# A change to a kernel

A Trainium2 kernel in raw Bass. Each change is traced through the code before it is run; then its result is given, and at the end why.

## The inputs

From the reference program:

~~~python
kernel_name = 'mk_conv_preact_d4_conv_nchw8_r4_adc212'
~~~

The reference program's inputs, by name, type and shape:

~~~text
x: float32 [2, 8, 256, 256]
L0_conv_w1: float32 [8, 256, 1024]
L0_conv_b1: float32 [8, 1024]
L0_conv_w2: float32 [8, 1024, 256]
L0_conv_b2: float32 [8, 256]
L1_conv_weight: float32 [8, 8, 3, 3]
L1_conv_bias: float32 [8]
L2_conv_w1: float32 [8, 256, 1024]
L2_conv_b1: float32 [8, 1024]
L2_conv_w2: float32 [8, 1024, 256]
L2_conv_b2: float32 [8, 256]
L3_conv_w1: float32 [8, 256, 1024]
L3_conv_b1: float32 [8, 1024]
L3_conv_w2: float32 [8, 1024, 256]
L3_conv_b2: float32 [8, 256]
~~~

## The kernel

This version passes the check below. Parts that the changes do not touch are left out, as marked.

~~~python
from contextlib import ExitStack
import concourse.bass as bass
import concourse.mybir as mybir
F32 = mybir.dt.float32
F32R = mybir.dt.float32r
ALU = mybir.AluOpType
ACT = mybir.ActivationFunctionType
AX = mybir.AxisListType
B, C, N, D, H = 2, 8, 256, 256, 1024
PART = 128
DC = D // PART
NC = N // PART
TOK = B * N
HT = H // PART
NPAIR = C // 2
LAYERS = 3
EXPERTS = LAYERS * C
BCOLS = C * HT + C * DC
GN_EPS = 1e-5
RING = 4
GROUPS = 2
SPAN = PART // GROUPS
KS = 3
ROWS = PART // C
OUTR = ROWS - (KS - 1)
NBLK = -(-D // OUTR)
DP = OUTR * (NBLK - 1) + ROWS
NP = N + 2
TILES = -(-NBLK // 2)
CRING = 4
BANKS = 3
BOTH = tuple(range(B))
HALVED = (C - 1, C)
PASSES = [(E, bs) for E in range(EXPERTS) for bs in (((0,), (1,)) if E in HALVED else (BOTH,))]
UNITS = HT * len(PASSES)
def pass_of(E, b):
    return next(p for p, (e, bs) in enumerate(PASSES) if e == E and b in bs)
def first_pass(E):
    return pass_of(E, 0)
def last_pass(E):
    return pass_of(E, B - 1)
def unit(p, t):
    return HT * p + t
def halved(p):
    return len(PASSES[p][1]) == 1
def width(p):
    return N * len(PASSES[p][1])
SPLITS = [(p, b) for p, (E, bs) in enumerate(PASSES) for b in bs]
def split_no(p, b):
    return SPLITS.index((p, b))
def evicted_by(p):
    return DC * (p + 1)
PA, PB, PC, PD = (pass_of(E, b) for E in HALVED for b in range(B))
def split_steps():
    at = {}
    for p, b in SPLITS[2:]:
        if p == PD:
            at[unit(PC, 7)] = (p, b)
        elif p != PC:
            at[unit(p - 1, 2 + 2 * b)] = (p, b)
    return at
def weight_steps():
    at = {}
    for E in range(1, EXPERTS):
        p = first_pass(E) - 1
        steps = [unit(p, t) for t in range(HT)]
        if E in (C, C + 1):
            steps = [unit(p - 1 + i, t) for i in range(2) for t in (1, 3, 5, 7)]
        for k, u in enumerate(steps):
            at.setdefault(u, []).append((E, k))
    return at
SPLIT_AT = split_steps()
WEIGHTS_AT = weight_steps()
LAST = dict(evict=0, sums=1, aggregate=1, mean=3, eps=5, scale=6)
FIRST = dict(sums=13, aggregate=13, mean=14, eps=15, scale=16, split=17)
def usual(p):
    return dict(sums=unit(p, 0), aggregate=unit(p, 1), mean=unit(p, 3), variance=unit(p, 5), eps=unit(p, 6),
                scale=unit(p, 7))
JOBS = [
# ... lines 80 to 100 left out
NJOBS = len(JOBS)
CONV_JOBS = {b: [J for J, (e, bs, of, _) in enumerate(JOBS) if of == 0 and b in bs] for b in range(B)}
LAST_CONV_JOB = {b: max(CONV_JOBS[b]) for b in range(B)}
LAST_JOB = LAST_CONV_JOB[B - 1]
FIRST_JOB = LAST_JOB + 1
def jobs_at(stage, u):
    return [J for J, job in enumerate(JOBS) if job[3].get(stage) == u]
def job_of(E, b):
    f, e = divmod(E, C)
    of = (-1, 0.5, 1)[f]
    return next(J for J, job in enumerate(JOBS) if job[2] == of and job[0] == e - e % 2 and b in job[1])
def weighed(J):
    return sum(len(job[1]) for job in JOBS[:J])
def rows_back(k):
    d, end = OUTR * k, min(OUTR * (k + 1), D)
    j = 1
    parts = []
    while d < end:
        n = min(end, (d // SPAN + 1) * SPAN) - d
        parts.append((j, n, d // PART, d % PART // SPAN, d % SPAN))
        d, j = d + n, j + n
    return parts
PIECES_BACK = sum(len(rows_back(k)) for k in range(NBLK))
def blocks(q):
    b, i = divmod(q, TILES)
    return b, slice(2 * i, min(2 * i + 2, NBLK))
def tile_width(q):
    b, own = blocks(q)
    return own.stop - own.start
def build(nc, x, w1, b1, w2, b2, cw, cb, out):
    x1_dram = nc.dram_tensor("x1_scratch", (C, DP, TOK), F32, kind="Internal").ap()
    with ExitStack() as ctx:
        def sb(name, shape, dt=F32, where=ctx):
            return where.enter_context(nc.sbuf_tensor(name, shape, dt))
        def bank(name):
            return ctx.enter_context(nc.psum_tensor(name, [PART, 512], F32))
        def sem(name):
            return ctx.enter_context(nc.semaphore(name))
        XT = sb("XT", [PART, DC, B, C, N])
        W1raw = sb("W1raw", [PART, DC, H])
        W2raw = sb("W2raw", [PART, HT, D])
        W1h = sb("W1h", [PART, 2, DC, H], F32R)
        W1l = sb("W1l", [PART, 2, DC, H], F32R)
        W2h = sb("W2h", [PART, 2, HT, D], F32R)
        W2l = sb("W2l", [PART, 2, HT, D], F32R)
        Xh = sb("Xh", [PART, 2, DC, B, N], F32R)
        with ExitStack() as use:
            XN = sb("XN", [PART, 2, DC, B, N], F32, use)
        Xl = sb("Xl", [PART, 2, DC, B, N], F32R)
        ident = sb("ident", [PART, PART])
        ones_mean = sb("ones_mean", [PART, PART])
        half = sb("half", [PART, B])
        gelu_table = sb("gelu_table", [PART, B])
        bias1_rows = sb("bias1_rows", [C * HT, LAYERS, PART])
# ... lines 155 to 158 left out
        BN = sb("BN", [PART, 2, B, 2, 6])
        MV = sb("MV", [PART, B, 2])
        NEG = sb("NEG", [PART, B])
        DM = sb("DM", [PART, B])
        Q = sb("Q", [PART, B])
        VE = sb("VE", [PART, B])
        RS = sb("RS", [PART, B])
        ST = sb("ST", [PART, NJOBS, 2, 2 * B])
        CST = sb("CST", [PART, 2 * B])
        group = sb("group", [PART, NPAIR])
        of_group = sb("of_group", [PART, NPAIR, 2])
        conv_bias = sb("conv_bias", [PART, C])
        conv_mean = sb("conv_mean", [PART, 1])
        BAND = sb("BAND", [PART, KS, ROWS, C], F32R)
        with ExitStack() as use:
            conv_rep = sb("conv_rep", [PART, C, KS * KS], F32, use)
            conv_out = sb("conv_out", [PART, C * KS * KS], F32, use)
            conv_abs = sb("conv_abs", [PART, C * KS * KS], F32, use)
            conv_sum = sb("conv_sum", [PART, 1], F32, use)
            conv_neg = sb("conv_neg", [PART, C, KS * KS], F32, use)
            conv_sign = sb("conv_sign", [PART, C, KS * KS], F32, use)
            member = sb("member", [PART, NPAIR, 2, ROWS], F32, use)
            diag = sb("diag", [PART, KS, C, ROWS], F32, use)
            mask = sb("mask", [PART, KS, ROWS], F32, use)
            band_tap = sb("band_tap", [PART, KS, ROWS, C], F32, use)
            band_sum = sb("band_sum", [PART, ROWS, C], F32, use)
        with ExitStack() as use:
            CN = sb("CN", [PART, CRING, 2, NP], F32, use)
        Cl = sb("Cl", [PART, CRING, 2, NP], F32R)
        Ch = sb("Ch", [PART, CRING, 2, NP], F32R)
        with ExitStack() as use:
            NAT = sb("NAT", [PART, NPAIR, B, 2, NC, D], F32, use)
        with ExitStack() as use:
            XFIN = sb("XFIN", [PART, 2, DC, B, N], F32, use)
            OUTT = sb("OUTT", [PART, B, NC, D], F32, use)
        XC = sb("XC", [PART, B, NBLK, NP])
        with ExitStack() as use:
            HR = sb("HR", [PART, RING, TOK], F32, use)
        Hl = sb("Hl", [PART, RING, TOK], F32R)
        Hh = sb("Hh", [PART, RING, TOK], F32R)
        G1 = [bank(f"G1_{i}") for i in range(2)]
        ACC = [[bank(f"ACC_{i}_{m}") for m in range(DC)] for i in range(2)]
        STAT = bank("STAT")
        TR = bank("TR")
        ROT = [ACC[1][0], ACC[1][1], ACC[0][0], ACC[0][1]]
        x_first = [sem(f"x_first{i}") for i in range(2 * B)]
        x_in = [sem(f"x_in{g}") for g in range(1, NPAIR)]
        w1_in, w2_in, bias_in, conv_in = sem("w1_in"), sem("w2_in"), sem("bias_in"), sem("conv_in")
# ... lines 207 to 209 left out
        bn_done, mv_done, mean_mm, dm_done = sem("bn_done"), sem("mv_done"), sem("mean_mm"), sem("dm_done")
        q_done, var_mm, ve_done, rs_done, st_done = (sem("q_done"), sem("var_mm"), sem("ve_done"), sem("rs_done"),
                                                     sem("st_done"))
        whi, wlo = sem("whi"), sem("wlo")
        xn_done, xhi, xlo = sem("xn_done"), sem("xhi"), sem("xlo")
        g1_done, gelu_done, hhi, hlo, g2_done = (sem("g1_done"), sem("gelu_done"), sem("hhi"), sem("hlo"),
                                                 sem("g2_done"))
# ... lines 217 to 222 left out
        cn_done, chi, clo, conv_mm, cadded = (sem("cn_done"), sem("chi"), sem("clo"), sem("conv_mm"), sem("cadded"))
# ... lines 224 to 227 left out
        block = ctx.enter_context(nc.Block())
        def wait(eng, s, value):
            if value > 0:
                eng.wait_ge(s, value)
        def acc(p, m):
            return ACC[p % 2][m][:, 0:width(p)]
        def conv_bank(q):
            return (ACC[PC % 2] + [TR])[q % BANKS]
        def w1_loaded(E):
            return 16 * min(E + 1, C) + 16 * GROUPS * max(E + 1 - C, 0)
        def w2_columns(w, E):
            return w.rearrange("p t (c g i) -> p (t c) g i", c=DC, g=GROUPS)
        def w2_stored(w, E):
            if E < C:
                return w2_columns(w, E)
            return w.rearrange("p t (c i g) -> p (t c) g i", c=DC, g=GROUPS)
        def bank_of(i):
            return ROT[i] if i < 4 else ROT[i % 2] if i < 8 else TR
        def evacuated(i):
            return (in_evac_dve, i // 2 - 2) if i % 2 == 0 else (in_evac_act, i // 2 + 3)
        def same_slot(p):
            E, bs = PASSES[p]
            return [pass_of(E - 2, b) for b in bs] if E >= 2 else []
        @block.sync
        def _(sp):
            def load_x(g):
                for b in range(B):
                    sp.dma_start(NAT[:, g, b], x[b, 2 * g:2 * g + 2].rearrange("e (c p) d -> p e c d", p=PART)
                                 ).then_inc(x_in[g - 1], 16)
            def load_w1(E):
                f, e = divmod(E, C)
                wait(sp, wlo, 8 * E - 4)
                if f == 0:
                    sp.dma_start(W1raw[:], w1[f][e].rearrange("(c p) h -> p c h", p=PART)).then_inc(w1_in, 16)
                    return
                for g in range(GROUPS):
                    sp.dma_start(W1raw[g:PART:GROUPS], w1[f][e].rearrange("(c g i) h -> g i c h", g=GROUPS, i=SPAN)[g]
                                 ).then_inc(w1_in, 16)
            def load_w2(E):
                f, e = divmod(E, C)
                wait(sp, wlo, 8 * E)
                sp.dma_start(W2raw[:], w2[f][e].rearrange("(t p) d -> p t d", p=PART)).then_inc(w2_in, 16)
            for i in range(2 * B):
                e, b = divmod(i, B)
                sp.dma_start(NAT[:, 0, b, e], x[b, e].rearrange("(c p) d -> p c d", p=PART)).then_inc(x_first[i], 16)
            load_w1(0)
            for f in range(LAYERS):
                sp.dma_start(bias1_rows[:, f, :], b1[f].rearrange("e (t p) -> (e t) p", p=PART)).then_inc(bias_in, 16)
                sp.dma_start(bias2_rows[C * DC * f:C * DC * (f + 1)], b2[f].rearrange("e (c p) -> (e c) p", p=PART)
                             ).then_inc(bias_in, 16)
# ... lines 278 to 280 left out
            for i in range(C):
                sp.dma_start(conv_rep[i:PART:C], cw[:, i].rearrange("o a b -> o (a b)").unsqueeze(0)
                             .broadcast_to([ROWS, C, KS * KS])).then_inc(conv_in, 16)
            sp.dma_start(conv_out[:], cw.rearrange("o i a b -> o (i a b)").unsqueeze(0)
                         .broadcast_to([ROWS, C, C * KS * KS])).then_inc(conv_in, 16)
            sp.dma_start(conv_bias[:], cb.unsqueeze(0).broadcast_to([PART, C])).then_inc(conv_in, 16)
            load_x(2)
            load_w2(1)
            load_x(3)
            def store_x1(e, bs, done):
                sp.wait_ge(evicted, evicted_by(pass_of(e, bs[-1])))
                cols = slice(bs[0] * N, (bs[-1] + 1) * N)
                rows = x1_dram[e, :, cols].rearrange("r (b n) -> r b n", n=N)
                for i, b in enumerate(bs):
                    sp.dma_start(rows[1:D + 1, i].rearrange("(c p) n -> p c n", p=PART), XT[:, :, b, e]
                                 ).then_inc(done, 16)
                    sp.dma_start(rows[D + 1:DP, i], XT[PART - 1:PART, DC - 1, b, e].unsqueeze(1)
                                 .broadcast_to([1, DP - D - 1, N])).then_inc(done, 16)
                sp.dma_start(rows[0:1], XT[0:1, 0, bs[0]:bs[-1] + 1, e]).then_inc(done, 16)
            def load_xc(e, bs, stored, value, done):
                if e == 0:
                    sp.wait_ge(in_tr, B * C)
                sp.wait_ge(stored, value)
                for b in bs:
                    first = x1_dram[e, 0:ROWS, b * N:(b + 1) * N]
                    windows = bass.AP(tensor=first.tensor, offset=first.offset,
                                      ap=[[TOK, ROWS], [OUTR * TOK, NBLK], [1, N]])
                    sp.dma_start(XC[e:PART:C, b, :, 1:N + 1], windows).then_inc(done, 16)
            def give_back(q):
                b, own = blocks(q)
                sp.wait_ge(cadded, q + 1)
                for k in range(own.start, own.stop):
                    for j, n, c, g, i in rows_back(k):
                        sp.dma_start(XT[GROUPS * i + g:GROUPS * (i + n):GROUPS, c, b].rearrange("p o n -> p (o n)"),
                                     XC[j * C:(j + n) * C, b, k, 1:N + 1]).then_inc(x2_in[b], 16)
            for E in range(2, C + 1):
                if E >= 3:
                    store_x1(E - 3, BOTH, x1_out)
                load_w1(E)
                if E >= 3:
                    load_xc(E - 3, BOTH, x1_out, 80 * (E - 2), xc_in)
                load_w2(E)
            store_x1(C - 2, BOTH, x1_out)
            load_xc(C - 2, BOTH, x1_out, 80 * (C - 1), xc_in)
            for b in range(B):
                store_x1(C - 1, (b,), x1_last[b])
                load_xc(C - 1, (b,), x1_last[b], 48, xc_last[b])
            for q in range(TILES):
                give_back(q)
            load_w1(C + 1)
            load_w2(C + 1)
            for q in range(TILES, B * TILES):
                give_back(q)
            for E in range(C + 2, 2 * C):
                load_w1(E)
                load_w2(E)
            def store_out(e, b, n):
                sp.wait_ge(out_evac, 2 * n - 1 + b)
                sp.dma_start(out[b, e].rearrange("(c p) d -> p c d", p=PART), OUTT[:, b]).then_inc(out_st[b], 16)
            for e in range(C):
                load_w1(2 * C + e)
# ... lines 342 to 349 left out
            for b in range(B):
                sp.wait_ge(out_st[b], 16 * C)
        @block.gpsimd
        def _(pool):
            nc.gpsimd.memset(ident[:], 0.0).then_inc(diag_zero, 1)
            nc.gpsimd.memset(ones_mean[:], 1.0 / PART).then_inc(consts, 1)
            nc.gpsimd.memset(half[:], -0.5).then_inc(consts, 1)
            nc.gpsimd.memset(diag[:], 0.0).then_inc(diag_zero, 1)
            nc.gpsimd.memset(member[:], 0.0).then_inc(diag_zero, 1)
            pool.wait_ge(diag_zero, 1)
            nc.gpsimd.affine_select(out=ident[:], in_=ident[:], compare_op=ALU.not_equal, fill=1.0, base=0,
# ... lines 361 to 369 left out
            def rstd(J):
                bs = JOBS[J][1]
                own = slice(bs[0], bs[-1] + 1)
                pool.wait_ge(ve_done, J + 1)
                nc.gpsimd.tensor_tensor(RS[:, own], VE[:, own], half[:, own], ALU.pow).then_inc(rs_done, 1)
            def double_edges(b):
                pool.wait_ge(xc_in, 16 * B * (C - 1))
                pool.wait_ge(xc_last[b], 16)
                nc.gpsimd.tensor_copy(XC[:, b, :, 0:1], XC[:, b, :, 1:2]).then_inc(pads, 1)
                nc.gpsimd.tensor_copy(XC[:, b, :, NP - 1:NP], XC[:, b, :, N:N + 1]).then_inc(pads, 1)
                pool.wait_ge(pads, 2 + 2 * b)
            def normalise_tile(q):
                b, own = blocks(q)
                if q == 0:
                    pool.wait_ge(prep, 5 + KS + KS * (KS + 2))
                wait(pool, conv_mm, q - CRING + 1)
                nc.gpsimd.tensor_scalar(CN[:, q % CRING, 0:tile_width(q)], XC[:, b, own], CST[:, b:b + 1],
                                        CST[:, B + b:B + b + 1], ALU.mult, ALU.add).then_inc(cn_done, 1)
# ... lines 388 to 396 left out
        def _(act):
            def x_evac(i):
                e, b = divmod(i, B)
                act.wait_ge(in_tr, i + 1)
                if i < 4:
                    act.wait_ge(bn_done, i + 1)
                src = bank_of(i)
                nc.scalar.activation(XT[:, :, b, e], src[:].rearrange("p (c n) -> p c n", c=DC), ACT.Copy
                                     ).then_inc(in_evac_act, 1)
            def w_hi(E, k):
                par, free = E % 2, HT * (last_pass(E - 2) + 1) if E >= 2 else 0
                if k < 4:
                    act.wait_ge(w1_in, w1_loaded(E))
                    wait(act, g1_done, free)
                    c, hh = divmod(k, 2)
                    at = slice(hh * 512, hh * 512 + 512)
                    dst, src = W1h[:, par, c, at], W1raw[:, c, at]
                else:
                    act.wait_ge(w2_in, 16 * (E + 1))
                    wait(act, g2_done, free)
                    at = slice(2 * (k - 4), 2 * (k - 4) + 2)
                    dst, src = w2_stored(W2h[:, par, at], E), w2_columns(W2raw[:, at], E)
                nc.scalar.activation(dst, src, ACT.Copy).then_inc(whi, 1)
            def x_hi(p, b):
                par = PASSES[p][0] % 2
                act.wait_ge(xn_done, split_no(p, b) + 1)
                nc.scalar.activation(Xh[:, par, :, b], XN[:, par, :, b], ACT.Copy).then_inc(xhi, 1)
            def gelu(u):
                p, t = divmod(u, HT)
                E, n = PASSES[p][0], width(p)
                f, e = divmod(E, C)
                act.wait_ge(g1_done, u + 1)
                wait(act, g2_done, u - RING + 1)
                act_of_layer = ACT.Gelu if f == LAYERS - 1 else ACT.Gelu_apprx_tanh
                col = HT * e + t
                nc.scalar.activation(HR[:, u % RING, 0:n], G1[u % 2][:, 0:n], act_of_layer,
                                     bias=BT1[:, f, col:col + 1]).then_inc(gelu_done, 1)
                act.wait_ge(gelu_done, u + 1)
                nc.scalar.activation(Hh[:, u % RING, 0:n], HR[:, u % RING, 0:n], ACT.Copy
                                     ).then_inc(hhi, 1)
            def conv_high(q):
                w = tile_width(q)
                act.wait_ge(cn_done, q + 1)
                nc.scalar.activation(Ch[:, q % CRING, 0:w], CN[:, q % CRING, 0:w], ACT.Copy).then_inc(chi, 1)
            def out_evac_step(E, b, src=TR):
                n = E - 2 * C
                act.wait_ge(out_tr, 2 * n + b + 1)
                wait(act, out_st[b], 16 * n)
                nc.scalar.activation(OUTT[:, b].rearrange("p r (c g i) -> p (r c) g i", c=DC, g=GROUPS),
                                     src[:].rearrange("p (a i g) -> p a g i", i=SPAN, g=GROUPS), ACT.Copy
                                     ).then_inc(out_evac, 1)
            act.wait_ge(consts, 2)
            nc.scalar.activation(gelu_table[:], half[:], ACT.Gelu_apprx_tanh)
            for i in range(4):
# ... lines 451 to 455 left out
            for k in range(4, 8):
                w_hi(0, k)
            act.wait_ge(bias_t, 1 + LAYERS)
            for u in range(UNITS):
                p, t = divmod(u, HT)
                E = PASSES[p][0]
# ... lines 462 to 478 left out
                out_evac_step(EXPERTS - 1, b, (TR, G1[0])[b])
        @block.vector
        def _(dve):
            def x_evac(i):
                e, b = divmod(i, B)
                dve.wait_ge(in_tr, i + 1)
                nc.vector.tensor_copy(XT[:, :, b, e], bank_of(i)[:].rearrange("p (c n) -> p c n", c=DC)
                                      ).then_inc(in_evac_dve, 1)
            def sums(J, channels=(0, 1)):
                e, bs, of, steps = JOBS[J]
                for b in bs:
                    for i in channels:
                        if of == 0:
                            dve.wait_ge(evicted, evicted_by(pass_of(e + i, b)))
                        elif of == 0.5:
                            dve.wait_ge(x2_in[b], 16 * PIECES_BACK)
                        elif of == 1:
                            dve.wait_ge(evicted, evicted_by(pass_of(C + e + i, b)))
                        nc.vector.bn_stats(BN[:, J % 2, b, i], XT[:, :, b, e + i]).then_inc(bn_done, 1)
                if of == 0.5:
                    dve.wait_ge(bn_done, 2 * (weighed(J) + len(bs)))
                    for i in channels:
                        at = BN[:, J % 2, bs[0]:bs[-1] + 1, i, 1:5:3]
                        nc.vector.tensor_scalar(at, at, conv_bias[:, e + i:e + i + 1], None, ALU.add
                                                ).then_inc(mean_fixed, 1)
            def aggregate(J):
                bs = JOBS[J][1]
                dve.wait_ge(bn_done, 2 * (weighed(J) + len(bs)))
                if JOBS[J][2] == 0.5:
                    dve.wait_ge(mean_fixed, 2 * (J - FIRST_JOB + 1))
                for b in bs:
                    nc.vector.bn_aggr(MV[:, b], BN[:, J % 2, b].rearrange("p i s -> p (i s)")).then_inc(mv_done, 1)
            def deviate(J):
                bs = JOBS[J][1]
                own = slice(bs[0], bs[-1] + 1)
                dve.wait_ge(mean_mm, J + 1)
                nc.vector.tensor_scalar(NEG[:, own], STAT[:, own], -1.0, None, ALU.mult)
                nc.vector.tensor_tensor(DM[:, own], MV[:, own, 0], STAT[:, own], ALU.subtract).then_inc(dm_done, 1)
                dve.wait_ge(dm_done, J + 1)
                for b in bs:
                    nc.vector.scalar_tensor_tensor(Q[:, b:b + 1], DM[:, b:b + 1], DM[:, b:b + 1], MV[:, b, 1:2],
                                                   ALU.mult, ALU.add).then_inc(q_done, 1)
            def add_eps(J):
                bs = JOBS[J][1]
                dve.wait_ge(var_mm, J + 1)
                nc.vector.tensor_scalar(VE[:, bs[0]:bs[-1] + 1], STAT[:, B + bs[0]:B + bs[-1] + 1], GN_EPS, None,
                                        ALU.add).then_inc(ve_done, 1)
            def scale_shift(J):
                e, bs, of, _ = JOBS[J]
                own, shift = slice(bs[0], bs[-1] + 1), slice(B + bs[0], B + bs[-1] + 1)
                dve.wait_ge(rs_done, J + 1)
                for i in range(2):
                    nc.vector.tensor_copy(ST[:, J, i, own], RS[:, own])
                    bias = conv_bias[:, e + i:e + i + 1] if of == 0.5 else 0.0
                    ins = nc.vector.scalar_tensor_tensor(ST[:, J, i, shift], NEG[:, own], bias, RS[:, own],
                                                         ALU.add, ALU.mult)
                ins.then_inc(st_done, 1)
            def w_lo(E, k):
                par = E % 2
                dve.wait_ge(whi, 8 * E + k + 1)
                if k < 4:
                    c, hh = divmod(k, 2)
                    at = slice(hh * 512, hh * 512 + 512)
                    dst, src, high = W1l[:, par, c, at], W1raw[:, c, at], W1h[:, par, c, at]
                else:
                    at = slice(2 * (k - 4), 2 * (k - 4) + 2)
                    dst, high = w2_stored(W2l[:, par, at], E), w2_stored(W2h[:, par, at], E)
                    src = w2_columns(W2raw[:, at], E)
                nc.vector.tensor_tensor(dst, src, high.bitcast(F32), ALU.subtract).then_inc(wlo, 1)
            def norm(p, b):
                E = PASSES[p][0]
                par, J = E % 2, job_of(E, b)
                dve.wait_ge(st_done, J + 1)
                if E >= 2:
                    dve.wait_ge(g1_done, HT * (pass_of(E - 2, b) + 1))
                nc.vector.tensor_scalar(XN[:, par, :, b], XT[:, :, b, E % C], ST[:, J, E % 2, b:b + 1],
                                        ST[:, J, E % 2, B + b:B + b + 1], ALU.mult, ALU.add).then_inc(xn_done, 1)
            def x_lo(p, b):
                par = PASSES[p][0] % 2
                dve.wait_ge(xhi, split_no(p, b) + 1)
                nc.vector.tensor_tensor(Xl[:, par, :, b], XN[:, par, :, b],
                                        Xh[:, par, :, b].bitcast(F32), ALU.subtract).then_inc(xlo, 1)
            def h_lo(u):
                n = width(u // HT)
                dve.wait_ge(hhi, u + 1)
                nc.vector.tensor_tensor(Hl[:, u % RING, 0:n], HR[:, u % RING, 0:n],
                                        Hh[:, u % RING, 0:n].bitcast(F32), ALU.subtract).then_inc(hlo, 1)
            def evict(p, bs=None):
                E, bs = PASSES[p][0], bs or PASSES[p][1]
                f, e = divmod(E, C)
                dve.wait_ge(g2_done, HT * (p + 1))
                if f == LAYERS - 1:
                    wait(dve, out_tr, 2 * (E - 2 * C) - 2)
                own = slice(bs[0], bs[-1] + 1)
                cols = slice(0, width(p)) if len(bs) == len(PASSES[p][1]) else slice(bs[0] * N, (bs[-1] + 1) * N)
                for m in range(DC):
                    at = XT[:, m, own, e]
                    dst = XFIN[:, E % 2, m, own] if f == LAYERS - 1 else at
                    nc.vector.scalar_tensor_tensor(dst, acc(p, m)[:, cols].rearrange("p (b n) -> p b n", n=N),
                                                   BT2[:, f, e, m:m + 1], at, ALU.add, ALU.add).then_inc(evicted, 1)
            def to_partitions(b):
                dve.wait_ge(st_done, LAST_CONV_JOB[b] + 1)
                for g, J in enumerate(CONV_JOBS[b]):
                    nc.vector.tensor_scalar(of_group[:, g, :], ST[:, J, 0, b:2 * B:B], group[:, g:g + 1], None, ALU.mult
                                            ).then_inc(cst_done, 1) if g == NPAIR - 1 else (
                        nc.vector.tensor_scalar(of_group[:, g, :], ST[:, J, 0, b:2 * B:B], group[:, g:g + 1], None,
                                                ALU.mult))
                dve.wait_ge(cst_done, 2 * b + 1)
                nc.vector.tensor_reduce(CST[:, b:2 * B:B], of_group[:].rearrange("p g s -> p s g"), AX.X, ALU.add
                                        ).then_inc(cst_done, 1)
            def signs_and_means():
                dve.wait_ge(conv_in, 16 * (C + 2))
                dve.wait_ge(consts, 4 + KS)
                nc.vector.tensor_scalar(conv_neg[:], conv_rep[:], 0.0, None, ALU.is_lt).then_inc(prep, 1)
                nc.vector.scalar_tensor_tensor(conv_abs[:], conv_out[:], -1.0, conv_out[:], ALU.mult, ALU.max,
                                               accum_out=conv_sum[:]).then_inc(prep, 1)
                for kw in range(KS):
                    nc.vector.tensor_reduce(mask[:, kw], diag[:, kw].rearrange("p c j -> p j c"), AX.X, ALU.add
                                            ).then_inc(prep, 1)
                nc.vector.tensor_reduce(group[:], member[:].rearrange("p g i j -> p g (i j)"), AX.X, ALU.add
                                        ).then_inc(prep, 1)
                dve.wait_ge(prep, 3 + KS)
                nc.vector.scalar_tensor_tensor(conv_sign[:], conv_rep[:], 0.0, conv_neg[:], ALU.is_gt, ALU.subtract
                                               ).then_inc(prep, 1)
                nc.vector.tensor_scalar(conv_mean[:], conv_sum[:], 1.0 / (C * KS * KS), None, ALU.mult
                                        ).then_inc(prep, 1)
            def bias_of_next():
                at = BT2[:, 1]
                nc.vector.tensor_tensor(at, at, conv_bias[:].unsqueeze(2).broadcast_to([PART, C, DC]), ALU.add)
            def band(kh):
                before = 5 + KS + kh * (KS + 2)
                dve.wait_ge(prep, before)
                sign = conv_sign[:].rearrange("p o (a b) -> p a b o", a=KS)
                for kw in range(KS):
                    nc.vector.tensor_tensor(band_tap[:, kw],
                                            sign[:, kh, kw:kw + 1].broadcast_to([PART, ROWS, C]),
                                            mask[:, kw].unsqueeze(2).broadcast_to([PART, ROWS, C]), ALU.mult
                                            ).then_inc(prep, 1)
                dve.wait_ge(prep, before + KS)
                nc.vector.tensor_tensor(band_sum[:], band_tap[:, 0], band_tap[:, 1], ALU.add).then_inc(prep, 1)
                dve.wait_ge(prep, before + KS + 1)
                nc.vector.tensor_tensor(BAND[:, kh], band_sum[:], band_tap[:, 2], ALU.add).then_inc(prep, 1)
            def conv_low(q):
                w = tile_width(q)
                dve.wait_ge(chi, q + 1)
                nc.vector.tensor_tensor(Cl[:, q % CRING, 0:w], CN[:, q % CRING, 0:w],
                                        Ch[:, q % CRING, 0:w].bitcast(F32), ALU.subtract).then_inc(clo, 1)
            def conv_add(q):
                b, own = blocks(q)
                w = tile_width(q)
                dve.wait_ge(conv_mm, q + 1)
                at = XC[:, b, own, 1:N + 1]
                nc.vector.scalar_tensor_tensor(at, conv_bank(q)[:, 0:w * N].rearrange("p (k n) -> p k n", k=w),
                                               conv_mean[:, 0:1], at, ALU.mult, ALU.add).then_inc(cadded, 1)
# ... lines 633 to 659 left out
            for i in range(4):
                e, b = divmod(i, B)
                dve.wait_ge(in_tr, i + 1)
                nc.vector.bn_stats(BN[:, 0, b, e], ROT[i][:]).then_inc(bn_done, 1)
            aggregate(0)
            deviate(0)
# ... lines 666 to 673 left out
            nc.vector.tensor_copy(bias2_apart[:].rearrange("r (i g) -> r g i", g=GROUPS),
                                  bias2_rows[:].rearrange("r (g i) -> r g i", g=GROUPS)).then_inc(bias_moved, 1)
            for b in range(B):
                w_lo(0, 2 + b)
# ... lines 678 to 688 left out
            for u in range(UNITS):
                p, t = divmod(u, HT)
                E = PASSES[p][0]
# ... lines 692 to 746 left out
        def _(pe):
# ... lines 748 to 766 left out
            def stay_busy(n):
                for _ in range(n):
                    nc.tensor.matmul(G1[1][:, 0:PART], ident[:], ones_mean[:], start=True, stop=True)
            def mean_over_partitions(J):
                bs = JOBS[J][1]
                pe.wait_ge(mv_done, weighed(J) + len(bs))
                wait(pe, ve_done, J)
                nc.tensor.matmul(STAT[:, bs[0]:bs[-1] + 1], ones_mean[:], MV[:, bs[0]:bs[-1] + 1, 0], start=True,
                                 stop=True).then_inc(mean_mm, 1)
            def variance_over_partitions(J):
                bs = JOBS[J][1]
                pe.wait_ge(q_done, weighed(J) + len(bs))
                nc.tensor.matmul(STAT[:, B + bs[0]:B + bs[-1] + 1], ones_mean[:], Q[:, bs[0]:bs[-1] + 1], start=True,
                                 stop=True).then_inc(var_mm, 1)
            def g1(u):
                p, t = divmod(u, HT)
                E, bs = PASSES[p]
                par, n = E % 2, width(p)
                wait(pe, gelu_done, u - 1)
                if t == 0:
                    pe.wait_ge(xlo, split_no(p, bs[-1]) + 1)
# ... lines 788 to 790 left out
                for i, (w, xx, c) in enumerate(parts):
                    rhs = xx[:, par, c, bs[0]:bs[-1] + 1].rearrange("p b n -> p (b n)")
                    ins = nc.tensor.matmul(G1[u % 2][:, 0:n], w[:, par, c, col], rhs,
                                           start=i == 0, stop=i == len(parts) - 1)
                ins.then_inc(g1_done, 1)
            def g2(u):
                p, t = divmod(u, HT)
# ... lines 798 to 801 left out
                if t == 0:
                    wait(pe, evicted, evicted_by(p - 2))
                    if p == PC:
                        pe.wait_ge(cadded, B * TILES)
                high, low = Hh[:, u % RING, 0:n], Hl[:, u % RING, 0:n]
                for m in range(DC):
                    col = slice(m * PART, (m + 1) * PART)
                    nc.tensor.matmul(acc(p, m), W2l[:, par, t, col], high, start=t == 0, stop=False)
                    nc.tensor.matmul(acc(p, m), W2h[:, par, t, col], high, start=False, stop=False)
                pe.wait_ge(hlo, u + 1)
                for m in range(DC):
                    col = slice(m * PART, (m + 1) * PART)
                    ins = nc.tensor.matmul(acc(p, m), W2h[:, par, t, col], low, start=False, stop=t == HT - 1)
                ins.then_inc(g2_done, 1)
            def conv_tile(q):
                w = tile_width(q)
                if q == 0:
                    pe.wait_ge(prep, 5 + KS + KS * (KS + 2))
                    pe.wait_ge(evicted, evicted_by(PA))
                pe.wait_ge(chi, q + 1)
                wait(pe, cadded, q - BANKS + 1)
                parts = [(xx, kh) for xx in (Ch, Cl) for kh in range(KS)]
                for i, (xx, kh) in enumerate(parts):
                    if i == KS:
                        pe.wait_ge(clo, q + 1)
                    ins = nc.tensor.matmul(conv_bank(q)[:, 0:w * N].rearrange("p (k n) -> p k n", k=w),
                                           BAND[:, kh].rearrange("p j o -> p (j o)"),
                                           xx[:, q % CRING, 0:w, kh:kh + N], start=i == 0, stop=i == len(parts) - 1)
                ins.then_inc(conv_mm, 1)
            def out_transpose(E, b, dst=TR):
                n = E - 2 * C
                pe.wait_ge(evicted, evicted_by(len(PASSES) - EXPERTS + E) + (b * DC if E == EXPERTS - 1 else 0))
                if dst is TR:
                    wait(pe, out_evac, 2 * n + b)
                for r in range(NC):
                    for c in range(DC):
                        at = r * D + c * PART
                        ins = nc.tensor.transpose(dst[:, at:at + PART], XFIN[:, E % 2, c, b, r * PART:(r + 1) * PART],
                                                  ident[:])
                ins.then_inc(out_tr, 1)
# ... lines 842 to 850 left out
            for f in range(LAYERS):
                nc.tensor.transpose(TR[:, f * C * HT:(f + 1) * C * HT], bias1_rows[:, f, :],
                                    ident[0:C * HT, 0:C * HT]).then_inc(bias_tr, 1)
            n = LAYERS * C * DC
            pe.wait_ge(bias_moved, 1)
            for i, rows in enumerate((bias2_rows, bias2_apart)):
                at = LAYERS * C * HT + i * n
                nc.tensor.transpose(TR[:, at:at + n], rows[:], ident[0:n, 0:n]).then_inc(bias_tr, 1)
            stay_busy(16)
            for u in range(UNITS):
                p, t = divmod(u, HT)
                E = PASSES[p][0]
# ... lines 863 to 893 left out
_INS = {"x": (B, C, N, D)}
for _l in ("L0", "L2", "L3"):
    _INS.update({f"{_l}_conv_w1": (C, D, H), f"{_l}_conv_b1": (C, H), f"{_l}_conv_w2": (C, H, D),
                 f"{_l}_conv_b2": (C, D)})
_INS.update({"L1_conv_weight": (C, C, KS, KS), "L1_conv_bias": (C,)})
def kernel(**inputs):
    import numpy as np
    import concourse.bacc as bacc
    from concourse.bass_utils import run_bass_kernel_spmd
    nc = bacc.Bacc("TRN2", target_bir_lowering=False, num_devices=1)
    arrays, t = {}, {}
    for name, shape in _INS.items():
        arrays[f"in_{name}"] = np.ascontiguousarray(inputs[name])
        t[name] = nc.dram_tensor(f"in_{name}", shape, F32, kind="ExternalInput").ap()
    out = nc.dram_tensor("out_x", (B, C, N, D), F32, kind="ExternalOutput").ap()
    layers = ("L0", "L2", "L3")
# ... lines 910 to 914 left out
~~~

## The check

Each version is built for the chip and then run in the instruction-level simulator with its race detector on. The run must end, and the outputs must be finite and agree with the reference within bounds. A version can fail by a data race, a semaphore race, a deadlock, NaN or inf, wrong values, a read of memory that it has not written, or a refusal by the build. The simulator fills memory that was never written with NaN and refuses most reads of bytes that still belong to an earlier tile.

## Change 1, to the kernel above

~~~diff
--- before.py
+++ after.py
@@ -27,7 +27,7 @@
 DP = OUTR * (NBLK - 1) + ROWS
 NP = N + 2
 TILES = -(-NBLK // 2)
-CRING = 4
+CRING, HRING = 4, 3
 BANKS = 3
 BOTH = tuple(range(B))
 HALVED = (C - 1, C)
@@ -64,8 +64,10 @@
     for E in range(1, EXPERTS):
         p = first_pass(E) - 1
         steps = [unit(p, t) for t in range(HT)]
-        if E in (C, C + 1):
-            steps = [unit(p - 1 + i, t) for i in range(2) for t in (1, 3, 5, 7)]
+        if E == C:
+            steps = [unit(q, t) for q in (PA, PB) for t in (1, 3, 5, 7)]
+        elif E == C + 1:
+            steps = [unit(PC, 5), unit(PC, 7)] + [unit(PD, t) for t in (1, 2, 3, 5, 6, 7)]
         for k, u in enumerate(steps):
             at.setdefault(u, []).append((E, k))
     return at
@@ -136,16 +138,20 @@
             return ctx.enter_context(nc.psum_tensor(name, [PART, 512], F32))
         def sem(name):
             return ctx.enter_context(nc.semaphore(name))
-        XT = sb("XT", [PART, DC, B, C, N])
+        with ExitStack() as use:
+            CN = sb("CN", [PART, CRING, 2, NP], F32, use)
+        Cl = sb("Cl", [PART, CRING, 2, NP], F32R)
+        Ch = sb("Ch", [PART, HRING, 2, NP], F32R)
+        sb("spare_low", [PART, 224])
+        XT = sb("XT", [PART, DC, C, B, N])
         W1raw = sb("W1raw", [PART, DC, H])
         W2raw = sb("W2raw", [PART, HT, D])
         W1h = sb("W1h", [PART, 2, DC, H], F32R)
         W1l = sb("W1l", [PART, 2, DC, H], F32R)
         W2h = sb("W2h", [PART, 2, HT, D], F32R)
         W2l = sb("W2l", [PART, 2, HT, D], F32R)
+        XN = sb("XN", [PART, DC, B, N])
         Xh = sb("Xh", [PART, 2, DC, B, N], F32R)
-        with ExitStack() as use:
-            XN = sb("XN", [PART, 2, DC, B, N], F32, use)
         Xl = sb("Xl", [PART, 2, DC, B, N], F32R)
         ident = sb("ident", [PART, PART])
         ones_mean = sb("ones_mean", [PART, PART])
@@ -165,37 +171,32 @@
         RS = sb("RS", [PART, B])
         ST = sb("ST", [PART, NJOBS, 2, 2 * B])
         CST = sb("CST", [PART, 2 * B])
+        conv_rep = sb("conv_rep", [PART, C, KS * KS])
+        conv_out = sb("conv_out", [PART, C * KS * KS])
+        member = sb("member", [PART, NPAIR, 2, ROWS])
         group = sb("group", [PART, NPAIR])
         of_group = sb("of_group", [PART, NPAIR, 2])
         conv_bias = sb("conv_bias", [PART, C])
         conv_mean = sb("conv_mean", [PART, 1])
+        conv_abs = sb("conv_abs", [PART, C * KS * KS])
+        conv_sum = sb("conv_sum", [PART, 1])
+        conv_neg = sb("conv_neg", [PART, C, KS * KS])
+        conv_sign = sb("conv_sign", [PART, C, KS * KS])
+        diag = sb("diag", [PART, KS, C, ROWS])
+        mask = sb("mask", [PART, KS, ROWS])
+        band_tap = sb("band_tap", [PART, KS, ROWS, C])
+        band_sum = sb("band_sum", [PART, ROWS, C])
         BAND = sb("BAND", [PART, KS, ROWS, C], F32R)
-        with ExitStack() as use:
-            conv_rep = sb("conv_rep", [PART, C, KS * KS], F32, use)
-            conv_out = sb("conv_out", [PART, C * KS * KS], F32, use)
-            conv_abs = sb("conv_abs", [PART, C * KS * KS], F32, use)
-            conv_sum = sb("conv_sum", [PART, 1], F32, use)
-            conv_neg = sb("conv_neg", [PART, C, KS * KS], F32, use)
-            conv_sign = sb("conv_sign", [PART, C, KS * KS], F32, use)
-            member = sb("member", [PART, NPAIR, 2, ROWS], F32, use)
-            diag = sb("diag", [PART, KS, C, ROWS], F32, use)
-            mask = sb("mask", [PART, KS, ROWS], F32, use)
-            band_tap = sb("band_tap", [PART, KS, ROWS, C], F32, use)
-            band_sum = sb("band_sum", [PART, ROWS, C], F32, use)
-        with ExitStack() as use:
-            CN = sb("CN", [PART, CRING, 2, NP], F32, use)
-        Cl = sb("Cl", [PART, CRING, 2, NP], F32R)
-        Ch = sb("Ch", [PART, CRING, 2, NP], F32R)
+        sb("spare_mid", [PART, 632])
         with ExitStack() as use:
             NAT = sb("NAT", [PART, NPAIR, B, 2, NC, D], F32, use)
         with ExitStack() as use:
             XFIN = sb("XFIN", [PART, 2, DC, B, N], F32, use)
             OUTT = sb("OUTT", [PART, B, NC, D], F32, use)
         XC = sb("XC", [PART, B, NBLK, NP])
-        with ExitStack() as use:
-            HR = sb("HR", [PART, RING, TOK], F32, use)
+        HR = sb("HR", [PART, 2, TOK])
+        Hh = sb("Hh", [PART, RING, TOK], F32R)
         Hl = sb("Hl", [PART, RING, TOK], F32R)
-        Hh = sb("Hh", [PART, RING, TOK], F32R)
         G1 = [bank(f"G1_{i}") for i in range(2)]
         ACC = [[bank(f"ACC_{i}_{m}") for m in range(DC)] for i in range(2)]
         STAT = bank("STAT")
@@ -292,11 +293,11 @@
                 cols = slice(bs[0] * N, (bs[-1] + 1) * N)
                 rows = x1_dram[e, :, cols].rearrange("r (b n) -> r b n", n=N)
                 for i, b in enumerate(bs):
-                    sp.dma_start(rows[1:D + 1, i].rearrange("(c p) n -> p c n", p=PART), XT[:, :, b, e]
+                    sp.dma_start(rows[1:D + 1, i].rearrange("(c p) n -> p c n", p=PART), XT[:, :, e, b]
                                  ).then_inc(done, 16)
-                    sp.dma_start(rows[D + 1:DP, i], XT[PART - 1:PART, DC - 1, b, e].unsqueeze(1)
+                    sp.dma_start(rows[D + 1:DP, i], XT[PART - 1:PART, DC - 1, e, b].unsqueeze(1)
                                  .broadcast_to([1, DP - D - 1, N])).then_inc(done, 16)
-                sp.dma_start(rows[0:1], XT[0:1, 0, bs[0]:bs[-1] + 1, e]).then_inc(done, 16)
+                sp.dma_start(rows[0:1], XT[0:1, 0, e, bs[0]:bs[-1] + 1]).then_inc(done, 16)
             def load_xc(e, bs, stored, value, done):
                 if e == 0:
                     sp.wait_ge(in_tr, B * C)
@@ -311,7 +312,7 @@
                 sp.wait_ge(cadded, q + 1)
                 for k in range(own.start, own.stop):
                     for j, n, c, g, i in rows_back(k):
-                        sp.dma_start(XT[GROUPS * i + g:GROUPS * (i + n):GROUPS, c, b].rearrange("p o n -> p (o n)"),
+                        sp.dma_start(XT[GROUPS * i + g:GROUPS * (i + n):GROUPS, c, :, b],
                                      XC[j * C:(j + n) * C, b, k, 1:N + 1]).then_inc(x2_in[b], 16)
             for E in range(2, C + 1):
                 if E >= 3:
@@ -325,12 +326,10 @@
             for b in range(B):
                 store_x1(C - 1, (b,), x1_last[b])
                 load_xc(C - 1, (b,), x1_last[b], 48, xc_last[b])
-            for q in range(TILES):
+            for q in range(B * TILES):
                 give_back(q)
             load_w1(C + 1)
             load_w2(C + 1)
-            for q in range(TILES, B * TILES):
-                give_back(q)
             for E in range(C + 2, 2 * C):
                 load_w1(E)
                 load_w2(E)
@@ -401,7 +400,7 @@
                 if i < 4:
                     act.wait_ge(bn_done, i + 1)
                 src = bank_of(i)
-                nc.scalar.activation(XT[:, :, b, e], src[:].rearrange("p (c n) -> p c n", c=DC), ACT.Copy
+                nc.scalar.activation(XT[:, :, e, b], src[:].rearrange("p (c n) -> p c n", c=DC), ACT.Copy
                                      ).then_inc(in_evac_act, 1)
             def w_hi(E, k):
                 par, free = E % 2, HT * (last_pass(E - 2) + 1) if E >= 2 else 0
@@ -418,26 +417,31 @@
                     dst, src = w2_stored(W2h[:, par, at], E), w2_columns(W2raw[:, at], E)
                 nc.scalar.activation(dst, src, ACT.Copy).then_inc(whi, 1)
             def x_hi(p, b):
-                par = PASSES[p][0] % 2
+                E = PASSES[p][0]
+                par = E % 2
                 act.wait_ge(xn_done, split_no(p, b) + 1)
-                nc.scalar.activation(Xh[:, par, :, b], XN[:, par, :, b], ACT.Copy).then_inc(xhi, 1)
+                if E >= 2:
+                    act.wait_ge(g1_done, HT * (pass_of(E - 2, b) + 1))
+                nc.scalar.activation(Xh[:, par, :, b], XN[:, :, b], ACT.Copy).then_inc(xhi, 1)
             def gelu(u):
                 p, t = divmod(u, HT)
                 E, n = PASSES[p][0], width(p)
                 f, e = divmod(E, C)
                 act.wait_ge(g1_done, u + 1)
-                wait(act, g2_done, u - RING + 1)
+                wait(act, hlo, u - 1)
                 act_of_layer = ACT.Gelu if f == LAYERS - 1 else ACT.Gelu_apprx_tanh
                 col = HT * e + t
-                nc.scalar.activation(HR[:, u % RING, 0:n], G1[u % 2][:, 0:n], act_of_layer,
+                nc.scalar.activation(HR[:, u % 2, 0:n], G1[u % 2][:, 0:n], act_of_layer,
                                      bias=BT1[:, f, col:col + 1]).then_inc(gelu_done, 1)
                 act.wait_ge(gelu_done, u + 1)
-                nc.scalar.activation(Hh[:, u % RING, 0:n], HR[:, u % RING, 0:n], ACT.Copy
+                wait(act, g2_done, u - RING + 1)
+                nc.scalar.activation(Hh[:, u % RING, 0:n], HR[:, u % 2, 0:n], ACT.Copy
                                      ).then_inc(hhi, 1)
             def conv_high(q):
                 w = tile_width(q)
                 act.wait_ge(cn_done, q + 1)
-                nc.scalar.activation(Ch[:, q % CRING, 0:w], CN[:, q % CRING, 0:w], ACT.Copy).then_inc(chi, 1)
+                wait(act, conv_mm, q - HRING + 1)
+                nc.scalar.activation(Ch[:, q % HRING, 0:w], CN[:, q % CRING, 0:w], ACT.Copy).then_inc(chi, 1)
             def out_evac_step(E, b, src=TR):
                 n = E - 2 * C
                 act.wait_ge(out_tr, 2 * n + b + 1)
@@ -482,7 +486,7 @@
             def x_evac(i):
                 e, b = divmod(i, B)
                 dve.wait_ge(in_tr, i + 1)
-                nc.vector.tensor_copy(XT[:, :, b, e], bank_of(i)[:].rearrange("p (c n) -> p c n", c=DC)
+                nc.vector.tensor_copy(XT[:, :, e, b], bank_of(i)[:].rearrange("p (c n) -> p c n", c=DC)
                                       ).then_inc(in_evac_dve, 1)
             def sums(J, channels=(0, 1)):
                 e, bs, of, steps = JOBS[J]
@@ -494,7 +498,7 @@
                             dve.wait_ge(x2_in[b], 16 * PIECES_BACK)
                         elif of == 1:
                             dve.wait_ge(evicted, evicted_by(pass_of(C + e + i, b)))
-                        nc.vector.bn_stats(BN[:, J % 2, b, i], XT[:, :, b, e + i]).then_inc(bn_done, 1)
+                        nc.vector.bn_stats(BN[:, J % 2, b, i], XT[:, :, e + i, b]).then_inc(bn_done, 1)
                 if of == 0.5:
                     dve.wait_ge(bn_done, 2 * (weighed(J) + len(bs)))
                     for i in channels:
@@ -547,21 +551,19 @@
                 nc.vector.tensor_tensor(dst, src, high.bitcast(F32), ALU.subtract).then_inc(wlo, 1)
             def norm(p, b):
                 E = PASSES[p][0]
-                par, J = E % 2, job_of(E, b)
+                J = job_of(E, b)
                 dve.wait_ge(st_done, J + 1)
-                if E >= 2:
-                    dve.wait_ge(g1_done, HT * (pass_of(E - 2, b) + 1))
-                nc.vector.tensor_scalar(XN[:, par, :, b], XT[:, :, b, E % C], ST[:, J, E % 2, b:b + 1],
+                nc.vector.tensor_scalar(XN[:, :, b], XT[:, :, E % C, b], ST[:, J, E % 2, b:b + 1],
                                         ST[:, J, E % 2, B + b:B + b + 1], ALU.mult, ALU.add).then_inc(xn_done, 1)
             def x_lo(p, b):
                 par = PASSES[p][0] % 2
                 dve.wait_ge(xhi, split_no(p, b) + 1)
-                nc.vector.tensor_tensor(Xl[:, par, :, b], XN[:, par, :, b],
+                nc.vector.tensor_tensor(Xl[:, par, :, b], XN[:, :, b],
                                         Xh[:, par, :, b].bitcast(F32), ALU.subtract).then_inc(xlo, 1)
             def h_lo(u):
                 n = width(u // HT)
                 dve.wait_ge(hhi, u + 1)
-                nc.vector.tensor_tensor(Hl[:, u % RING, 0:n], HR[:, u % RING, 0:n],
+                nc.vector.tensor_tensor(Hl[:, u % RING, 0:n], HR[:, u % 2, 0:n],
                                         Hh[:, u % RING, 0:n].bitcast(F32), ALU.subtract).then_inc(hlo, 1)
             def evict(p, bs=None):
                 E, bs = PASSES[p][0], bs or PASSES[p][1]
@@ -572,7 +574,7 @@
                 own = slice(bs[0], bs[-1] + 1)
                 cols = slice(0, width(p)) if len(bs) == len(PASSES[p][1]) else slice(bs[0] * N, (bs[-1] + 1) * N)
                 for m in range(DC):
-                    at = XT[:, m, own, e]
+                    at = XT[:, m, e, own]
                     dst = XFIN[:, E % 2, m, own] if f == LAYERS - 1 else at
                     nc.vector.scalar_tensor_tensor(dst, acc(p, m)[:, cols].rearrange("p (b n) -> p b n", n=N),
                                                    BT2[:, f, e, m:m + 1], at, ALU.add, ALU.add).then_inc(evicted, 1)
@@ -622,7 +624,7 @@
                 w = tile_width(q)
                 dve.wait_ge(chi, q + 1)
                 nc.vector.tensor_tensor(Cl[:, q % CRING, 0:w], CN[:, q % CRING, 0:w],
-                                        Ch[:, q % CRING, 0:w].bitcast(F32), ALU.subtract).then_inc(clo, 1)
+                                        Ch[:, q % HRING, 0:w].bitcast(F32), ALU.subtract).then_inc(clo, 1)
             def conv_add(q):
                 b, own = blocks(q)
                 w = tile_width(q)
@@ -820,13 +822,13 @@
                     pe.wait_ge(evicted, evicted_by(PA))
                 pe.wait_ge(chi, q + 1)
                 wait(pe, cadded, q - BANKS + 1)
-                parts = [(xx, kh) for xx in (Ch, Cl) for kh in range(KS)]
-                for i, (xx, kh) in enumerate(parts):
+                parts = [(xx, ring, kh) for xx, ring in ((Ch, HRING), (Cl, CRING)) for kh in range(KS)]
+                for i, (xx, ring, kh) in enumerate(parts):
                     if i == KS:
                         pe.wait_ge(clo, q + 1)
                     ins = nc.tensor.matmul(conv_bank(q)[:, 0:w * N].rearrange("p (k n) -> p k n", k=w),
                                            BAND[:, kh].rearrange("p j o -> p (j o)"),
-                                           xx[:, q % CRING, 0:w, kh:kh + N], start=i == 0, stop=i == len(parts) - 1)
+                                           xx[:, q % ring, 0:w, kh:kh + N], start=i == 0, stop=i == len(parts) - 1)
                 ins.then_inc(conv_mm, 1)
             def out_transpose(E, b, dst=TR):
                 n = E - 2 * C
@@ -900,7 +902,7 @@
     import numpy as np
     import concourse.bacc as bacc
     from concourse.bass_utils import run_bass_kernel_spmd
-    nc = bacc.Bacc("TRN2", target_bir_lowering=False, num_devices=1)
+    nc = bacc.Bacc("TRN2", target_bir_lowering=False, num_devices=1, dynamic_dma_scratch_size=1024)
     arrays, t = {}, {}
     for name, shape in _INS.items():
         arrays[f"in_{name}"] = np.ascontiguousarray(inputs[name])
~~~

### Trace

1. The diff in order.
 - `CRING, HRING = 4, 3`: ring lengths for CN/Cl and Ch.
 - `weight_steps`: E == 8 is rewritten; E == 9 moves to other units.
 - Allocation: CN, Cl, Ch and a spare come first. XT becomes [P, DC, C, B, N]. XN is one slot per batch and no longer lies under Xl. Conv temporaries stop sharing bytes with CN. HR has two slots, apart from Hl.
 - `store_x1`, `give_back`, `x_evac`, `sums`, `norm`, `evict`: XT indices swapped. `give_back` runs 0..19 before `load_w1(C + 1)`.
 - `x_hi`/`norm`: the g1_done wait moves from DVE to ACT.
 - `gelu`, `h_lo`: HR slot u % 2, new wait on hlo, g2_done wait moved down.
 - `conv_high`, `conv_low`, `conv_tile`: Ch slot q % 3, new wait on conv_mm.
 - `dynamic_dma_scratch_size=1024`.

2. Weight units. The passes are E 0..6 = 0..6, PA = 7, PB = 8, PC = 9, PD = 10, E 9 = 11. For E == 8 the old rule gave p = PB and units of PA and PB at 1, 3, 5, 7, so the new list is the same. E == 9 has 2 + 6 = 8 units, k = 0..7 in rising order, ending at unit(PD, 7), before pass 11. W_hi(9, k) needs g1_done or g2_done of 8 * 9 = 72, which is pass PB finished; units from (PC, 5) on lie well after that. Unit (PD, 2) now has both a weight piece and the split of (11, 0). Could that cross ACT and DVE? Ordinary passes already carry a piece at every t and splits at 2 and 4, so the same combined step occurs there with the same loop body.

3. The sync queue. `load_w1(9)` waits wlo 68 and now follows give_back(19), which needs cadded 20. Is there a cycle through w_hi(9, 0) at (PC, 5)? PE holds g2(PC, 0) on `pe.wait_ge(cadded, B * TILES)`, and that does not need weights 9. ACT reaches gelu(PC, 5) only if g2_done has gone past (PC, 1), because the Hh copy there needs g2(u - 4), so all 20 adds are already done by then. The x2_in totals per batch stay 16 * PIECES_BACK. `load_w1(10)` waits wlo 76, reached at (PD, 2). No cycle.

4. Space, in bytes per partition, added up because it is near the limit.
 - CN/Cl 8256 + Ch 6192 + spare 896 = 15344. XT 32768 gives 48112. Raw weights 16384 give 64496. Split weights 65536 give 130032. XN 4096, Xh 8192, Xl 8192 give 150512.
 - ident, ones_mean, half, gelu_table, bias1_rows: 2576, giving 153088. Hidden lines 155 to 158 hold bias2_rows, bias2_apart, BT1, BT2; by their uses 512 + 512 + 768 + 192 = 1984, giving 155072.
 - Statistics: BN 192, MV 16, five of 8, CST 16, ST 32 * NJOBS (576): near 155910. Conv tensors 5732 + 84 and BAND 1536: near 163260. spare_mid 2528: near 165790.
 - XC 2 * 19 * 258 * 4 = 39216 covers NAT (32768) and XFIN + OUTT (12288): near 205010. HR 4096, Hh 8192, Hl 8192: near 225490.
 The Trainium skill, on SBUF, gives 224 KiB active less the scratch carveout; 229376 - 1024 = 228352. About 2860 bytes remain, enough for some hundreds of bytes of rounding. The carveout serves descriptors for DMAs from GpSimd; every printed DMA is on `sp`. The old sum is near 210200 against about 212,800, a similar margin.

5. XT layout. Every printed use moves to [.., e, b]. `evict`'s `XT[:, m, e, own]` is [P, nb, 256], equal to the PSUM view. The row 0 store is [1, nb, 256] on both sides. `give_back`: first piece k = 0, d = 0, n = 14, so partitions 0, 2, .., 26, destination [14, 8, 256]; source `XC[8:120]` is [112, 256]. Both hold 28672 elements in the order row, channel, n, since XC partition is r * 8 + e. With g = 1 the slice starts at 2i + 1 and stops at 2(i + n), still n rows. Partitions come from dim 0 alone on both sides, as required.

6. Does norm(p, b) overwrite XN while something reads it? Readers are x_hi(p', b) and x_lo(p', b) of the previous split of the same b. x_lo waits `xhi >= split_no + 1`, so once DVE has run it, ACT's read is complete; x_lo's own read posts xlo, which PE's g1 waits for at t == 0, and DVE learns of that through g1_done, gelu and hhi in a later h_lo. Uses of one b are a pass or more apart: b = 1 at (PA, 4) for PB, then (PC, 7) for PD, then (PD, 4) for pass 11. Distinct b use distinct bytes. The removed wait protected Xl when XN lay on it; XN now has its own bytes.

7. Who protects Xh and Xl? x_hi waits `g1_done, HT * (pass_of(E - 2, b) + 1)` before writing Xh. For E = 2: 8; for E = 9: b 0 at 64, b 1 at 72; for E = 23 likewise a finished pass. x_lo writes Xl only after xhi, which ACT posts past that wait, so PE's reads of the old Xl come before. PE reaches those counts before the step carrying the split, and ACT has already waited for later g1_done values in gelu, so the wait cannot hang.

8. HR with two slots. gelu(0), gelu(1): waits of -1 and 0 are skipped. gelu(2) writes slot 0 after hlo >= 1, so h_lo(0) has read it; h_lo(0) itself followed hhi 1, so ACT's copy is also ordered. gelu(100) needs hlo 99, h_lo(98). Hh slot u % 4 is written after g2_done >= u - 3, that is g2(u - 4). Hl is written after hhi u + 1, hence after the same g2. HR no longer shares bytes with Hl, so the gelu write needs no g2 wait.
 Can `hlo, u - 1` hang? h_lo(u - 2) needs only hhi u - 1, posted earlier on ACT. evict(p) ahead of it on DVE needs g2(8p + 7), whose inputs are older units; g1(v) needs only gelu(v - 2). The DVE loop's own order is left out, so this rests on h_lo running once per unit in order.

9. The conv ring. Cl lies exactly on CN (both 4 slots). conv_high(3) writes Ch slot 0 after conv_mm >= 1, so tile 0's matmuls are over; conv_low(0) read it before clo, which PE awaited. conv_high(19), slot 1, needs conv_mm 17, tile 16, also slot 1. CN slot 3 for q = 19 needs conv_mm 16, tile 15. PE reads Ch with ring 3 and Cl with ring 4, and conv_low reads Ch at q % HRING: all agree. conv_tile for tile q - 3 waits for chi, clo and cadded of older tiles, and at tile 0 also for prep and evicted. Whether ACT's program runs more than two tiles ahead of PE's around the gelus is decided in ACT's unit loop, and what DVE does between tiles in `beside_tile`, both left out; the three-bank wait already ties PE to DVE within three tiles.

10. Conv temporaries have separate bytes now, which only removes conflicts. CN's first write still waits for prep. XC over NAT keeps its in_tr wait, XFIN over XC keeps the x2_in chain.

11. Weighing. No printed line shows a race, a bad shape or a stale read. The riskiest new access is norm's unguarded write of the single XN, closed against ACT's read by `dve.wait_ge(xhi, split_no(p, b) + 1)` in x_lo ahead of it. What is left is a stall through the tighter Ch ring in the hidden schedule, or the space margin near 3 KB. The forecast is a pass.

Verdict before the run: it passes the check (chance of passing: 80 in 100).

### Result

The version passed the check.

## Why change 1 passed

A near version failed with a data race:

~~~text
RaceCondition: Single-core race (core 0)
READ(W2raw) without proper synchronization with prior op WRITE(W2raw) that updates w2_in to 176, but this READ only waited on w2_in >= 160. The prior op is SDMA packets on HWDGE queue of SP (qSPDynamicHW) engines 0,1,2,3,4,5,6,7,8,9,10,11,12,13,14,15 (#151 on engine 0).
Prior Instruction I-262 :  SP DMACopy wait:S[wlo]>=80 out=[dt.float32@W2raw_set:[[2048, 128], [256, 8], [1, 256]]] in=[dt.float32@in_L2_conv_w2_set+524288:[[256, 128], [32768, 8], [1, 256]]] queue=qSPDynamicHW mode=Copy oob_is_err=True cce_op=AluOpType.bypass single_packet=False ant_dge_precooked=True  update:S[w2_in]+=16
[cut]
~~~

From that version to this one:

~~~diff
--- before.py
+++ after.py
@@ -68,5 +68,5 @@
             steps = [unit(q, t) for q in (PA, PB) for t in (1, 3, 5, 7)]
         elif E == C + 1:
-            steps = [unit(PC, 5), unit(PC, 7)] + [unit(PD, t) for t in (1, 3, 5, 7)] + [unit(PD + 1, t) for t in (0, 2)]
+            steps = [unit(PC, 5), unit(PC, 7)] + [unit(PD, t) for t in (1, 2, 3, 5, 6, 7)]
         for k, u in enumerate(steps):
             at.setdefault(u, []).append((E, k))
@@ -143,5 +143,5 @@
         Cl = sb("Cl", [PART, CRING, 2, NP], F32R)
         Ch = sb("Ch", [PART, HRING, 2, NP], F32R)
-        sb("spare_low", [PART, 228])
+        sb("spare_low", [PART, 224])
         XT = sb("XT", [PART, DC, C, B, N])
         W1raw = sb("W1raw", [PART, DC, H])
@@ -188,5 +188,5 @@
         band_sum = sb("band_sum", [PART, ROWS, C])
         BAND = sb("BAND", [PART, KS, ROWS, C], F32R)
-        sb("spare_mid", [PART, 640])
+        sb("spare_mid", [PART, 632])
         with ExitStack() as use:
             NAT = sb("NAT", [PART, NPAIR, B, 2, NC, D], F32, use)
~~~

The fragile place is the schedule of split pieces for E = 9. `load_w2` guards the single W2raw with a bare count, `wait(sp, wlo, 8 * E)`, which proves experts 0 to E-1 split only if all their pieces come before any piece of E. That rule comes from the code.

This version ends E = 9 with `[unit(PD, t) for t in (1, 2, 3, 5, 6, 7)]`, k = 7 at unit(PD, 7). E = 10 starts at unit(PD + 1, 0), since its steps are the units of pass 11. So wlo reaches 80 only after `w_lo(9, 7)`, and the load cannot overtake a reader.

The near version put k = 6 and k = 7 at `unit(PD + 1, t) for t in (0, 2)`. By the list order, unit(PD + 1, 0) then held (9, 6) and (10, 0). After those, wlo is 72 + 7 + 1 = 80, with (9, 7) still due two units later. I-262 is the load for E = 10: it waits `S[wlo]>=80` and lifts w2_in to 176. The unordered read waited only for 160, which is `16 * (E + 1)` at E = 9; likely it is `w_hi(9, 7)`, as the message cuts off before naming it. The kernel before the change also ended E = 9 at unit(PD, 7), by `range(2) for t in (1, 3, 5, 7)`.

On a chip. No chip run of this version is shown, and a pass in the simulator leaves that open.

The trace in hindsight. The forecast was right. Step 2 came closest: its eight units end "at unit(PD, 7), before pass 11". It checked only the destination buffers' waits and not the raw buffer's wlo count, so the deciding reason was half given.

Step 6 is false in "Uses of one b are a pass or more apart": (PC, 7) and (PD, 4) are units 79 and 84, five apart, where a pass is eight. What closes ACT's read, x_lo's xhi wait, does not depend on that.

Step 8 is false in "g1(v) needs only gelu(v - 2)": at `t == 0`, `g1` also waits for `xlo`, which DVE posts in `x_lo`. Steps 8 and 9 leaned on unprinted loop order and `beside_tile`; step 4 guessed the bias tensors' bytes. The pass settles the simulated stall doubt and the build's space doubt.

To carry over. When pieces of work that share one cumulative semaphore are rescheduled, list them in issue order and check that no later expert's piece is counted before an earlier expert's last one, since a load into a single raw buffer trusts that total.
